# A change to a kernel

A Trainium2 kernel in raw Bass. Each change is traced through the code before it is run; then its result is given, and at the end why.

## The inputs

From the reference program:

~~~python
kernel_name = 'mk_macaron_d1_jaxref_r8_8325b7'
~~~

The reference program's inputs, by name, type and shape:

~~~text
L0_attn_x: float32 [32, 256, 128]
L0_attn_A_log: float32 [128, 16]
L0_attn_B_param: float32 [128, 16]
L0_attn_C_param: float32 [128, 16]
L0_attn_log_dt: float32 [128]
L0_attn_in_w: float32 [256, 128]
L0_attn_in_b: float32 [256]
L0_attn_out_w: float32 [128, 128]
L0_attn_out_b: float32 [128]
L0_attn_ln_g: float32 [128]
L0_attn_ln_b: float32 [128]
L0_ffn_gamma_x: float32 [128]
L0_ffn_gamma_slot: float32 [128]
L0_ffn_slot_embeds: float32 [8, 64, 128]
L0_ffn_w1: float32 [128, 512]
L0_ffn_w2: float32 [512, 128]
~~~

## The kernel

This version passes the check below. Parts that the changes do not touch are left out, as marked.

~~~python
import math
from contextlib import ExitStack
import concourse.bass as bass
from concourse import mybir
F32 = mybir.dt.float32
F32R = mybir.dt.float32r
F16 = mybir.dt.float16
BF16 = mybir.dt.bfloat16
ALU = mybir.AluOpType
ACT = mybir.ActivationFunctionType
AX = mybir.AxisListType.X
P = 128
LN_EPS = 1e-5
RMS_EPS = 1e-12
LOG_A_MIN = math.log(1e-8)
DT_MIN, DT_MAX = 1e-4, 1.0
CLIP = 10.0
HALF = 4096.0
WIDE = 32768.0
SHIFT = math.log(HALF)
ROUND = 2.0 ** -8
def macaron_kernel(nc, x_in, A_log, B_param, C_param, log_dt, in_w, in_b, out_w, out_b,
                   ln_g, ln_b, gamma_x, gamma_slot, slot_embeds, w1, w2, out):
    NB, SEQ, D = x_in.shape
    TT = SEQ // P
    NT = NB * TT
    NS = A_log.shape[1]
    SLOTS = slot_embeds.shape[0] * slot_embeds.shape[1]
    ST = SLOTS // P
    HID = w1.shape[1]
    HT = HID // P
    assert D == P and TT == 2 and ST == 4 and HT == 4 and NB % 2 == 0
    CH = 8
    NCH = D // CH
    RING = 10
    EARLY = 5
    BANKS = 8
    LAG0 = SEQ // 2 - 1
    KP = 384
    XCH = 8
    XB = NB // XCH
    x_dram = x_in.rearrange("b (h p) d -> p (b h) d", p=P)
    out_dram = out.rearrange("b (h p) d -> p (b h) d", p=P)
    resp_dram = nc.dram_tensor("resp_dram", [D, 2, KP], F16, kind="Internal")
    ctx = ExitStack()
    with ctx:
        def sb(name, shape, dt=F32, where=ctx):
            return where.enter_context(nc.sbuf_tensor(name, shape, dt))
        def psum(name, shape):
            return ctx.enter_context(nc.psum_tensor(name, shape, F32))
        def sem(name):
            return ctx.enter_context(nc.semaphore(name))
# ... lines 53 to 75 left out
        rstd = sb("rstd", [P, NT])
        mhalf = sb("mhalf", [P, ST])
        bn6 = sb("bn6", [P, 2, 6])
        bnm = sb("bnm", [P, 2, 6])
# ... lines 80 to 91 left out
        cscale = sb("cscale", [P, 1])
        colmax = sb("colmax", [P, ST], F32)
        ncolmax = sb("ncolmax", [P, ST], BF16)
        ncm = sb("ncm", [P, 2, ST], F32)
        rowmax = sb("rowmax", [P, TT], F32)
        nrowmax = sb("nrowmax", [P, TT], F32)
# ... lines 98 to 105 left out
        hT = sb("hT", [P, HT, SLOTS], F32, ffn)
        E_cTh = sb("E_cTh", [P, 2, ST, SEQ], F16, ffn)
        E_cTl = sb("E_cTl", [P, 2, ST, SEQ], F16, ffn)
        E_c = sb("E_c", [P, TT, SLOTS], F32, ffn)
        sTh = sb("sTh", [P, SLOTS], F32R, ffn)
        sTl = sb("sTl", [P, SLOTS], F32R, ffn)
        slots_n = sb("slots_n", [P, ST, D], F32, ffn)
        xTh = sb("xTh", [P, 2, SEQ], F32R, ffn)
        xTl = sb("xTl", [P, 2, SEQ], F32R, ffn)
        proch = sb("proch", [P, ST, D], F16, ffn)
        procl = sb("procl", [P, ST, D], F16, ffn)
        ffn.close()
        toep_late = sb("toep_late", [P, RING - EARLY, CH, 2, SEQ], F16)
        setup = ExitStack()
        raw_w1 = sb("raw_w1", [P, HID], F32, setup)
        raw_se = sb("raw_se", [P, ST, D], F32, setup)
        raw_in = sb("raw_in", [P, 2, D], F32, setup)
        raw_out = sb("raw_out", [P, D], F32, setup)
# ... lines 124 to 142 left out
        bscale = sb("bscale", [P, 1], F32, setup)
        sq = sb("sq", [P, ST, D], F32, setup)
        ss = sb("ss", [P, ST], F32, setup)
        ms = sb("ms", [P, ST], F32, setup)
        sef = sb("sef", [P, ST], F32, setup)
        se_n = sb("se_n", [P, ST, D], F32, setup)
        w1g = sb("w1g", [P, HID], F32, setup)
        lags = sb("lags", [P, SEQ], F32, setup)
# ... lines 151 to 176 left out
        bankH = psum("bankH", [P, 2, 512])
        bankM = psum("bankM", [P, 2, 512])
        LT = bankT[:, :, :].rearrange("p a (s t) -> p (a s) t", t=SEQ)
        SC = D + 2
# ... lines 181 to 210 left out
        gelu_s = [sem(f"gelu{k}_s") for k in range(HT)]
        proc_ps, proch_s, proc_s = (sem(n) for n in ("proc_ps", "proch_s", "proc_s"))
        out_ps, x_s = sem("out_ps"), sem("x_s")
        mscale_s, rstd_s = sem("mscale_s"), sem("rstd_s")
        xc_s, xm_s, mT_ps, mT_s = (sem(n) for n in ("xc_s", "xm_s", "mT_ps", "mT_s"))
# ... lines 216 to 222 left out
        def steps(eng, body, first, loop_from, loop_to, last):
            for i in range(first, loop_from):
                body(i, i % 2, lambda k, i=i: 0 <= i + k < NB)
            with eng.Fori(0, (loop_to - loop_from) // 2, 1) as j:
                for p in range(2):
                    body(j * 2 + (loop_from + p), (loop_from + p) % 2, lambda k: True)
            for i in range(loop_to, last + 1):
                body(i, i % 2, lambda k, i=i: 0 <= i + k < NB)
        def h_bank(k):
            return (bankH[:, 0, :], bankH[:, 1, :], bankM[:, 0, :], bankH[:, 0, :])[k]
        def i_is(i, n):
            return type(i) is int and i == n
        def tile(t, n=1):
            return x[:, bass.ds(t, n), :]
        FFN1 = dict(first=-3, loop_from=3, loop_to=NB - 3, last=NB + 2)
        FFN2 = dict(first=-4, loop_from=2, loop_to=NB - 4, last=NB - 1)
        def split3(eng, out_ap, ah, al, bh, bl):
            eng.matmul(out_ap, ah, bh, start=True, stop=False)
            eng.matmul(out_ap, ah, bl, start=False, stop=False)
            return eng.matmul(out_ap, al, bh, start=False, stop=True)
        def toep_slot(s):
            return toep_early[:, s, :, :, :] if s < EARLY else toep_late[:, s - EARLY, :, :, :]
        def toeplitz(s, c, part, lag):
            return toep_slot(s)[:, c, part, lag:lag + P]
        def u_part(part, b):
            v = u[:, :, part, :].rearrange("p c (h b) -> p h c b", h=2)
            return v[:, :, :, bass.ds(b, 1)].rearrange("p h c o -> p h (c o)")
        u32 = u[:, :, :, :].rearrange("p c s n -> p (c s n)").bitcast(F32).rearrange("p (c n) -> p c n", n=2 * NB)
        def y_of(c, n):
            return u32[:, bass.ds(c, n), :]
        def conv_bank(g):
            b = (bankH, bankM, bankL, bankT)[g % BANKS // 2]
            return b[:, g % 2, :].rearrange("p (c n) -> p c n", n=2 * NB)
        def conv_chunks(chunk):
            for g in range(NCH):
                chunk(g, g % RING)
        @block.sync
        def _(sp):
            sp.dma_start(raw_se[:, :, :], slot_embeds.rearrange("e t d -> (e t) d")
                         .rearrange("(s p) d -> p s d", p=P)).then_inc(w_se, 16)
            for c in range(XCH):
                sp.dma_start(x[:, c * XB * TT:(c + 1) * XB * TT, :],
                             x_dram[:, c * XB * TT:(c + 1) * XB * TT, :]).then_inc(x_in_s[c], 16)
                if c == 0:
                    sp.dma_start(raw_w1[:, :], w1).then_inc(w_w1, 16)
                    for dst, src in ((Alog, A_log), (Bp, B_param), (Cp, C_param)):
                        sp.dma_start(dst[:, :], src).then_inc(w_ssm, 16)
                    sp.dma_start(ldt[:, :], log_dt.rearrange("(d o) -> d o", o=1)).then_inc(w_ssm, 16)
                    sp.dma_start(raw_w2[:, :, :], w2.rearrange("(k p) d -> p k d", p=P)).then_inc(w_w2, 16)
                if c == 1:
                    sp.dma_start(raw_in[:, :, :], in_w.rearrange("(r p) d -> p r d", p=P)).then_inc(w_io, 16)
                    for r in range(2):
                        sp.dma_start(inb[:, r:r + 1], in_b[r * P:(r + 1) * P].rearrange("(p o) -> p o", o=1))\
                          .then_inc(w_io, 16)
                    sp.dma_start(grow[:, :], ln_g.partition_broadcast(P)).then_inc(w_io, 16)
                    sp.dma_start(brow[:, :], ln_b.partition_broadcast(P)).then_inc(w_io, 16)
                    sp.dma_start(raw_out[:, :], out_w).then_inc(w_io, 16)
                    sp.dma_start(obias[:, :], out_b.partition_broadcast(P)).then_inc(w_io, 16)
            sp.wait_ge(resp_s, 4)
            sp.dma_start(resp_dram[:, :, :], respp[:, :, :]).then_inc(resp_out, 16)
            sp.wait_ge(resp_out, 16)
            sp.wait_ge(mix_set, 1)
            for c in range(NCH):
                s = c % RING
                if EARLY <= c < RING:
                    sp.wait_ge((slots_ps, proc_ps, out_ps)[min(c - EARLY, 2)], NB)
                if c >= RING:
                    sp.wait_ge(conv_ps, c - RING + 1)
                for part in range(2):
                    src = bass.AP(resp_dram, c * CH * 2 * KP + part * KP,
                                  [[1, P], [2 * KP, CH], [1, SEQ]])
                    sp.dma_start(toep_slot(s)[:, :, part, :], src).then_inc(toep_s[s], 16)
            with sp.Fori(0, NB // 2 - 1, 1) as j:
                sp.wait_ge(x_s, j * 2 + (NB + 2))
                sp.dma_start(out_dram[:, bass.ds(j * 4, 4), :], x[:, bass.ds(j * 4, 4), :]).then_inc(stored, 16)
            for b in range(NB - 2, NB):
                sp.wait_ge(x_s, NB + b + 1)
                sp.dma_start(out_dram[:, b * TT:(b + 1) * TT, :], x[:, b * TT:(b + 1) * TT, :]).then_inc(stored, 16)
            sp.wait_ge(stored, 16 * (NB // 2 + 1))
        @block.gpsimd
        def _(pool):
# ... lines 304 to 320 left out
            def link(ins):
                count[0] += 1
                ins.then_inc(pool_seq, 1)
                pool.wait_ge(pool_seq, count[0])
            pool.wait_ge(se_floor, 1)
            pool.tensor_tensor(sef[:, :], ms[:, :], mhalf[:, :], ALU.pow).then_inc(se_scale, 1)
            def decay():
                pool.wait_ge(ssm_exp, 2)
                link(pool.tensor_scalar(dt[:, :], expdt[:, :], DT_MIN, DT_MAX, ALU.max, ALU.min))
                link(pool.tensor_scalar(logA[:, :], expA[:, :], dt[:, 0:1], -1.0, ALU.mult, ALU.mult))
                pool.tensor_scalar(logA[:, :], logA[:, :], LOG_A_MIN, 0.0, ALU.max, ALU.min).then_inc(logA_s, 1)
            def w1_parts():
                pool.wait_ge(w_w1, 32)
                link(pool.tensor_tensor(w1g[:, :], raw_w1[:, :], gxcol[:, :].to_broadcast([P, HID]), ALU.mult))
                pool.wait_ge(w1h_s, 1)
                pool.tensor_tensor(w1l[:, :], w1g[:, :], w1h[:, :].bitcast(F32), ALU.subtract).then_inc(w1_s, 1)
# ... lines 337 to 349 left out
            def response(q):
                n = NS // 4
                pool.wait_ge(powers_s, (q + 1) * n)
                mine = powers[:, q * n:(q + 1) * n, :]
                link(pool.tensor_tensor(mine, mine, cb[:, q * n:(q + 1) * n].unsqueeze(2).to_broadcast([P, n, SEQ]),
                                        ALU.mult))
                while n > 1:
                    n //= 2
                    link(pool.tensor_tensor(mine[:, 0:n, :], mine[:, 0:n, :], mine[:, n:2 * n, :], ALU.add))
                if q > 0:
                    so_far = powers[:, 0, :] if q == 1 else resp[:, :]
                    link(pool.tensor_tensor(resp[:, :], so_far, mine[:, 0, :], ALU.add))
            def response_parts():
                pool.memset(respp[:, :, 0:LAG0], 0.0).then_inc(resp_s, 1)
                pool.memset(respp[:, :, LAG0 + SEQ:KP], 0.0).then_inc(resp_s, 1)
                pool.tensor_copy(respp[:, 0, LAG0:LAG0 + SEQ], resp[:, :]).then_inc(resp_s, 1)
                pool.wait_ge(resp_s, 3)
                pool.tensor_tensor(respp[:, 1, LAG0:LAG0 + SEQ], resp[:, :], respp[:, 0, LAG0:LAG0 + SEQ],
                                   ALU.subtract).then_inc(resp_s, 1)
            def centred(dst, b, done, value):
                t = b * TT
                pool.tensor_tensor(dst, tile(t, TT), nmean[:, bass.ds(t, TT)].unsqueeze(2).to_broadcast([P, TT, D]),
                                   ALU.add).then_inc(done, 1)
                pool.wait_ge(done, value)
            def ffn_scale(base, i, par, has):
                if has(3):
                    pool.wait_ge(var_s, i + (base + 4))
                    pool.tensor_tensor(scale_x[:, 1 - par, :], floor_var[:, 1 - par, :], mhalf[:, 0:TT], ALU.pow)\
                        .then_inc(scale_s, 1)
            def xn_parts(base, i, par, has):
                if has(2):
                    pool.wait_ge(xn_s, i + (base + 3))
                    if has(0):
                        pool.wait_ge(slots_ps, i + (base + 1))
                    pool.tensor_tensor(xnh[:, par, :, 0:D], xn[:, par, :, :],
                                       zero[:, :].unsqueeze(2).to_broadcast([P, TT, D]), ALU.add).then_inc(xnh_s, 1)
                    pool.wait_ge(xnh_s, i + (base + 3))
                    pool.tensor_tensor(xnl[:, par, :, :], xn[:, par, :, :], xnh[:, par, :, 0:D], ALU.subtract)\
                        .then_inc(xnp_s, 1)
# ... lines 389 to 422 left out
            def residual(i, has):
                c = i + 4
                if has(3):
                    pool.wait_ge(upd_s, c)
                centred(res[:, :, :], c, rc_s, i + 5)
                pool.tensor_tensor(res2[:, :, :], res[:, :, :],
                                   rstd[:, bass.ds(c * TT, TT)].unsqueeze(2).to_broadcast([P, TT, D]),
                                   ALU.mult).then_inc(res_s, 1)
                pool.wait_ge(res_s, i + 5)
                pool.tensor_tensor(resb[:, :, :], res2[:, :, :], obias[:, :].unsqueeze(1).to_broadcast([P, TT, D]),
                                   ALU.add).then_inc(resb_s, 1)
# ... lines 434 to 454 left out
        def _(act):
# ... lines 456 to 458 left out
            act.wait_ge(w_se, 16)
            for s in range(ST):
                e = act.activation(sq[:, s, :], raw_se[:, s, :], ACT.Square, accum_out=ss[:, s:s + 1])
            e.then_inc(se_sum, 1)
# ... lines 463 to 475 left out
            def second_half(base, i):
                act.wait_ge(sT_ps, i + (base + 1))
                act.activation(sTh[:, :], bankM[:, 0, :], ACT.Copy).then_inc(sTh_s, 1)
                for k in range(HT):
                    act.wait_ge(h_ps[k], i + (base + 1))
                    act.activation(hT[:, k, :], h_bank(k), ACT.Gelu).then_inc(gelu_s[k], 1)
            def combine_weights(base, i, nxt):
                act.wait_ge(nrmax_s, i + (base + 2))
                for t in range(TT):
                    act.activation(E_c[:, t, :], bankL[:, t, :], ACT.Exp, bias=nrowmax[:, t:t + 1],
                                   accum_out=rowsum[:, nxt, t:t + 1]).then_inc(Ec_s[t], 1)
            def parts(base, i, nxt, has):
# ... lines 488 to 492 left out
                if has(0):
                    act.wait_ge(proc_ps, i + (base + 1))
                    act.activation(proch[:, :, :].rearrange("p s d -> p (s d)"), bankH[:, 1, :], ACT.Copy)\
                       .then_inc(proch_s, 1)
                if has(1):
                    for t in range(TT):
                        act.activation(E_d[:, t, :], bankL[:, t, :], ACT.Exp).then_inc(Ed_s[t], 1)
            def transposed_weights(base, i, nxt):
                act.wait_ge(EcT_ps, i + (base + 2))
                act.activation(E_cTh[:, nxt, :, :], LT, ACT.Copy, scale=HALF).then_inc(EcTh_s, 1)
                act.wait_ge(rslot_s, i + (base + 2))
                for s in range(2):
                    e = act.activation(slots_n[:, 2 + s, :], slot_ps[:, 1, s, 0:D], ACT.Copy, scale=rslot[:, 1, s:s + 1])
                e.then_inc(slots_s[1], 1)
            def body1(i, par, has):
# ... lines 508 to 515 left out
                if has(-2):
                    uz = bankM[:, 0, :].rearrange("p (h r c) -> p h r c", h=2, r=2)
                    act.wait_ge(uz_ps, i - 1)
                    act.activation(u_part(0, i - 2), uz[:, :, 0, :], ACT.Copy).then_inc(uh_s, 1)
# ... lines 520 to 526 left out
            def body2(i, par, has):
                if has(0):
                    second_half(NB, i)
                if has(1):
                    combine_weights(NB, i, 1 - par)
                if has(4):
                    act.wait_ge(ygT_ps, i + 5)
                    act.activation(mT[:, 0:SEQ], bankH[:, 0, 0:SEQ], ACT.Copy).then_inc(ygT_s, 1)
                parts(NB, i, 1 - par, has)
                if has(1):
                    transposed_weights(NB, i, 1 - par)
            steps(act, body1, **FFN1)
            act.sem_inc(y_s, BANKS)
            def take_y(g, s):
                act.wait_ge(conv_ps, g + 1)
                act.activation(y_of(g * CH, CH), conv_bank(g), ACT.Copy).then_inc(y_s, 1)
# ... lines 543 to 545 left out
        def _(dve):
            count = [0]
            def link(ins):
                count[0] += 1
                ins.then_inc(dve_seq, 1)
                dve.wait_ge(dve_seq, count[0])
# ... lines 552 to 561 left out
            dve.tensor_tensor(se_n[:, :, :], raw_se[:, :, :],
                              gslot[:, :].unsqueeze(1).to_broadcast([P, ST, D]), ALU.mult).then_inc(se_row, 1)
            dve.wait_ge(se_sum, 1)
            dve.tensor_scalar(ms[:, :], ss[:, :], 1.0 / D, RMS_EPS * RMS_EPS / D, ALU.mult, ALU.max).then_inc(se_floor, 1)
            def slots_scale():
                dve.wait_ge(se_row, 1)
                dve.wait_ge(se_scale, 1)
                for s in range(ST):
                    e = dve.tensor_scalar(se_n[:, s, :], se_n[:, s, :], sef[:, s:s + 1], None, ALU.mult)
                e.then_inc(se_row, 1)
            def slots_parts():
                dve.wait_ge(seT_ps, 1)
                link(dve.tensor_copy(seh[:, :], bankH[:, 0, :]))
                dve.tensor_tensor(sel[:, :], bankH[:, 0, :], seh[:, :].bitcast(F32), ALU.subtract).then_inc(se_s, 1)
            def in_rows():
                dve.wait_ge(w_io, 112)
                link(dve.tensor_tensor(inw[:, :, :], raw_in[:, :, :],
                                       brow[:, :].unsqueeze(1).to_broadcast([P, 2, D]), ALU.mult))
                link(dve.reduce_sum(bias[:, :], inw[:, :, :], AX))
                link(dve.tensor_tensor(bias[:, :], bias[:, :], inb[:, :], ALU.add))
                link(dve.tensor_tensor(inw[:, :, :], raw_in[:, :, :],
                                       grow[:, :].unsqueeze(1).to_broadcast([P, 2, D]), ALU.mult))
                link(dve.tensor_tensor(insq[:, 0, :], inw[:, 0, :], inw[:, 0, :], ALU.mult))
                link(dve.reduce_sum(n2[:, :], insq[:, 0, :], AX))
                dve.tensor_scalar(n2[:, :], n2[:, :], float(D) * 1.01, 1e-30, ALU.mult, ALU.max).then_inc(n2_s, 1)
# ... lines 587 to 592 left out
                                              op0=ALU.mult, op1=ALU.add))
                link(dve.tensor_scalar(ubound[:, :], ubound[:, :], 1.0 / HALF, None, ALU.mult))
                link(dve.reciprocal(rub[:, :], ubound[:, :]))
                link(dve.tensor_scalar(inw[:, 0, :], inw[:, 0, :], rub[:, 0:1], None, ALU.mult))
                link(dve.tensor_scalar(bias[:, 0:1], bias[:, 0:1], rub[:, 0:1], None, ALU.mult))
                dve.wait_ge(cbs_s, 1)
                dve.tensor_scalar(oscale[:, :], ubound[:, :], cbs[:, 0:1], None, ALU.mult).then_inc(in_row, 1)
            def in_parts():
                dve.wait_ge(inT_ps, 1)
                dve.tensor_copy(brep[:, :], bankH[:, 0, 0:2 * D]).then_inc(bias_s, 1)
                dve.tensor_copy(inT[:, :], bankM[:, 0, 0:2 * D])
                dve.tensor_scalar(outT[:, :], bankM[:, 0, 2 * D:3 * D], oscale[:, 0:1], None, ALU.mult)\
                   .then_inc(inT_s, 1)
            def bias_parts():
                dve.wait_ge(bias_s, 1)
                link(dve.tensor_copy(binh[:, :], brep[:, :]))
                link(dve.tensor_tensor(brep[:, :], brep[:, :], binh[:, :].bitcast(F32), ALU.subtract))
                dve.tensor_copy(binh[64:P, :], brep[64:P, :]).then_inc(mix_set, 1)
            def proc_bound():
                dve.wait_ge(bound_ps, 1)
                link(dve.reduce_max(w2max[:, :], bankH[:, 1, 0:D], AX))
                link(dve.tensor_tensor(b2[:, :], w2max[:, :], bankH[:, 1, D:D + 1], ALU.mult))
                dve.tensor_scalar(b2[:, :], b2[:, :], D * 1.01 / (WIDE * WIDE), 1e-30, ALU.mult, ALU.max)\
                   .then_inc(b2_s, 1)
            def w2_scale():
                dve.wait_ge(rb_s, 1)
                dve.wait_ge(w_w2, 16)
                dve.tensor_scalar(w2s[:, :, :], raw_w2[:, :, :], rb[:, 0:1], None, ALU.mult).then_inc(w2_s, 1)
                link(dve.reciprocal(bscale[:, :], rb[:, :]))
                link(dve.tensor_scalar(cscale[:, :], bscale[:, :], 0.5 / HALF, None, ALU.mult))
            def silu_z(i):
                z_b = z[:, :, bass.ds(i - 3, 1), :].rearrange("p h o c -> p h (o c)")
                dve.wait_ge(e_s, i - 2)
                dve.tensor_scalar(upd[:, :, :], sig[:, :, :], 1.0, None, ALU.add).then_inc(e1_s, 1)
                dve.wait_ge(e1_s, i - 2)
                dve.reciprocal(rsig[:, :, :], upd[:, :, :]).then_inc(sig_s, 1)
                dve.wait_ge(sig_s, i - 2)
                dve.wait_ge(zc_s, i - 2)
                dve.tensor_tensor(z_b, z_b, rsig[:, :, :], ALU.mult).then_inc(z_s, 1)
            def negate_rowmax(base, i):
                dve.wait_ge(rmax_s, i + (base + 2))
                dve.tensor_scalar(nrowmax[:, :], rowmax[:, :], -1.0, None, ALU.mult).then_inc(nrmax_s, 1)
            def ffn_body(base, i, par, has):
                first = base == 0
                nxt = 1 - par
                if has(1):
                    if first and has(-1):
                        dve.wait_ge(x_s, i)
                    if not first and has(3):
                        dve.wait_ge(mixed, i + 4)
                    dve.wait_ge(L_ps, i + (base + 2))
                    dve.reduce_max(rowmax[:, :], bankL[:, :, :], AX).then_inc(rmax_s, 1)
                    ahead = i_is(i, -1)
                    if ahead:
                        negate_rowmax(base, i)
                    dve.wait_ge(LT_ps, i + (base + 2))
                    dve.reduce_max(colmax[:, :], LT, AX).then_inc(cmax_s, 1)
                    if not ahead:
                        negate_rowmax(base, i)
                    dve.wait_ge(cmax_s, i + (base + 2))
                    for k, slack in enumerate((ROUND, -ROUND)):
                        e = dve.tensor_scalar(ncm[:, k, :], colmax[:, :], -1.0 - slack, SHIFT, ALU.mult, ALU.add)
                    e.then_inc(ncm_s, 1)
                    dve.wait_ge(ncm_s, i + (base + 2))
                    dve.tensor_tensor(ncolmax[:, :], ncm[:, 0, :], ncm[:, 1, :], ALU.min).then_inc(ncmax_s, 1)
                elif first and has(-1):
                    dve.wait_ge(x_s, i)
                elif not first and has(3):
                    dve.wait_ge(mixed, i + 4)
                if first and i_is(i, 1):
                    in_scale()
                if has(2):
                    dve.wait_ge(xT_ps, i + (base + 3))
                    dve.tensor_copy(xTh[:, par, :], bankM[:, 1, 0:SEQ]).then_inc(xTh_s, 1)
                    dve.wait_ge(xTh_s, i + (base + 3))
                    dve.tensor_tensor(xTl[:, par, :], bankM[:, 1, 0:SEQ], xTh[:, par, :].bitcast(F32),
                                      ALU.subtract).then_inc(xT_s, 1)
                if first and i_is(i, -2):
                    slots_parts()
                if first and i_is(i, -1):
                    proc_bound()
                if has(3):
                    if first and type(i) is int and (i + 3) % XB == 0:
                        dve.wait_ge(x_in_s[(i + 3) // XB], 16)
                    if first and i_is(i, 2):
                        for c in range((i + 3) // XB + 1, XCH):
                            dve.wait_ge(x_in_s[c], 16)
                    for t in range(TT):
                        e = dve.bn_stats(bn6[:, t, :], tile((i + 3) * TT + t).rearrange("p o d -> p (o d)"))
                    e.then_inc(bn_s, 1)
                again = first and has(-1)
                if again:
                    for t in range(TT):
                        e = dve.bn_stats(bnm[:, t, :], tile((i - 1) * TT + t).rearrange("p o d -> p (o d)"))
                    e.then_inc(mbn_s, 1)
                if first and i_is(i, 0):
                    in_rows()
                if first and i_is(i, 2):
                    bias_parts()
                draining = type(i) is int and i >= NB
                if first and has(-3) and not draining:
                    silu_z(i)
                if has(3):
                    dve.wait_ge(bn_s, i + (base + 4))
                if again:
                    dve.wait_ge(mbn_s, i)
                if has(0):
                    dve.wait_ge(proch_s, i + (base + 1))
                    dve.tensor_tensor(procl[:, :, :].rearrange("p s d -> p (s d)"), bankH[:, 1, :],
                                      proch[:, :, :].rearrange("p s d -> p (s d)"), ALU.subtract).then_inc(proc_s, 1)
                if has(1):
                    for t in range(TT):
                        dve.wait_ge(Ed_s[t], i + (base + 2))
                        e = dve.tensor_tensor(E_dl[:, t, :], E_d[:, t, :], E_dh[:, t, :], ALU.subtract)
                    e.then_inc(Edl_s, 1)
                if has(3):
                    for t in range(TT):
                        e = dve.bn_aggr(mean_var[:, nxt, t, :], bn6[:, t, :])
                    e.then_inc(mv_s, 1)
                if again:
                    for t in range(TT):
                        e = dve.bn_aggr(new_mv[:, t, :], bnm[:, t, :])
                    e.then_inc(mag_s, 1)
                if has(3):
                    dve.wait_ge(mv_s, i + (base + 4))
                    dve.tensor_scalar(floor_var[:, nxt, :], mean_var[:, nxt, :, 1],
                                      LN_EPS * RMS_EPS * RMS_EPS / D, None, ALU.max).then_inc(var_s, 1)
                if again:
                    dve.wait_ge(mag_s, i)
                    if has(-3) and not has(3):
                        dve.wait_ge(rstd_s, i - 2)
                    dve.tensor_scalar(mix_var[:, 0, nxt, :], new_mv[:, :, 1], 1.0 + LN_EPS, LN_EPS * LN_EPS,
                                      ALU.mult, ALU.add)
                    dve.tensor_scalar(mix_var[:, 1, nxt, :], new_mv[:, :, 1], LN_EPS, None, ALU.add).then_inc(mvar_s, 1)
                    dve.tensor_scalar(nmean[:, bass.ds((i - 1) * TT, TT)], new_mv[:, :, 0], -1.0, None, ALU.mult)\
                       .then_inc(mvar_s, 1)
                if first and i_is(i, 1):
                    in_parts()
                if first and has(-3) and draining:
                    silu_z(i)
                side = not first and has(4)
                if first and has(-2):
                    uz = bankM[:, 0, :].rearrange("p (h r c) -> p h r c", h=2, r=2)
                    dve.wait_ge(uh_s, i - 1)
                    dve.wait_ge(zc_s, i - 1)
                    dve.tensor_tensor(u_part(1, i - 2), uz[:, :, 0, :], u_part(0, i - 2), ALU.subtract).then_inc(u_s, 1)
                if side:
                    dve.wait_ge(resb_s, i + 5)
                    dve.wait_ge(o_ps, i + 5)
                    dve.tensor_tensor(upd[:, :, :], bankM[:, 0, 0:SEQ].rearrange("p (h d) -> p h d", h=2),
                                      resb[:, :, :], ALU.add).then_inc(upd_s, 1)
                if has(1):
                    dve.wait_ge(slots_ps, i + (base + 2))
                    dve.reciprocal(rslot[:, :, :], slot_ps[:, :, :, D]).then_inc(rslot_s, 1)
                    dve.wait_ge(Ec_s[TT - 1], i + (base + 2))
                    dve.reciprocal(rrow[:, :], rowsum[:, nxt, :]).then_inc(rrow_s, 1)
                    dve.wait_ge(rslot_s, i + (base + 2))
                    dve.tensor_tensor(slots_n[:, 0:2, :], slot_ps[:, 0, :, 0:D],
                                      rslot[:, 0, :].unsqueeze(2).to_broadcast([P, 2, D]), ALU.mult)\
                       .then_inc(slots_s[0], 1)
                if has(1):
                    dve.wait_ge(EcTh_s, i + (base + 2))
                    dve.scalar_tensor_tensor(out=E_cTl[:, nxt, :, :], in0=LT, scalar=HALF, in1=E_cTh[:, nxt, :, :],
                                             op0=ALU.mult, op1=ALU.subtract).then_inc(EcT_s, 1)
                    dve.wait_ge(sTh_s, i + (base + 2))
                    dve.tensor_tensor(sTl[:, :], bankM[:, 0, :], sTh[:, :].bitcast(F32), ALU.subtract).then_inc(sT_s, 1)
                if side:
                    dve.wait_ge(upd_s, i + 5)
                    dve.tensor_scalar(updc[:, :, :], upd[:, :, :], CLIP, -CLIP, ALU.min, ALU.max).then_inc(updc_s, 1)
                if first and i_is(i, -1):
                    w2_scale()
                if has(1):
                    dve.wait_ge(rrow_s, i + (base + 2))
                    dve.tensor_scalar(hrrow[:, nxt, :], rrow[:, :], cscale[:, 0:1], None, ALU.mult).then_inc(hrrow_s, 1)
                if side:
                    dve.wait_ge(updc_s, i + 5)
                    dve.tensor_tensor(tile((i + 4) * TT, TT), tile((i + 4) * TT, TT), updc[:, :, :], ALU.add)\
                       .then_inc(mixed, 1)
                if first and i_is(i, -3):
                    slots_scale()
                if has(3):
                    dve.wait_ge(scale_s, i + (base + 4))
                    for t in range(TT):
                        e = dve.tensor_scalar(xn[:, nxt, t, 0:D].unsqueeze(1), tile((i + 3) * TT + t),
                                              mean_var[:, nxt, t, 0:1], scale_x[:, nxt, t:t + 1],
                                              ALU.subtract, ALU.mult)
                    e.then_inc(xn_s, 1)
                if has(0):
                    dve.wait_ge(hrrow_s, i + (base + 1))
                    dve.wait_ge(out_ps, i + (base + 1))
                    for t in range(TT):
                        n = i * TT + t
                        e = dve.scalar_tensor_tensor(out=tile(n), in0=bankM[:, 1, t * D:(t + 1) * D].unsqueeze(1),
                                                     scalar=hrrow[:, par, t:t + 1], in1=tile(n),
                                                     op0=ALU.mult, op1=ALU.add)
                    e.then_inc(x_s, 1)
            steps(dve, lambda i, par, has: ffn_body(0, i, par, has), **FFN1)
            steps(dve, lambda i, par, has: ffn_body(NB, i, par, has), **FFN2)
        @block.tensor
        def _(pe):
            def combine(par, t):
                dst = bankM[:, 1, t * D:(t + 1) * D]
                for s in range(ST):
                    eh, el = (m[:, par, s, t * P:(t + 1) * P] for m in (E_cTh, E_cTl))
                    pe.matmul(dst, eh, proch[:, s, :], start=(s == 0), stop=False)
                    pe.matmul(dst, eh, procl[:, s, :], start=False, stop=False)
                    e = pe.matmul(dst, el, proch[:, s, :], start=False, stop=(s == ST - 1))
                return e
            def set_up_slots():
                pe.wait_ge(se_row, 2)
                for s in range(ST):
                    e = pe.transpose(bankH[:, 0, s * P:(s + 1) * P], se_n[:, s, :], ident[:, :])
                e.then_inc(seT_ps, 1)
                pe.wait_ge(ones_s, 1)
                pe.wait_ge(wsum_s, 2)
                for k in range(HT):
                    pe.matmul(bankH[:, 1, 0:D], ones[:, :], w2sq[:, k, :], start=(k == 0), stop=(k == HT - 1))
                pe.matmul(bankH[:, 1, D:D + 1], ones[:, :], w1sum[:, :], start=True, stop=True).then_inc(bound_ps, 1)
            def set_up_mixer():
                pe.wait_ge(in_row, 1)
                pe.wait_ge(w_io, 112)
                for r in range(2):
                    pe.transpose(bankM[:, 0, r * D:(r + 1) * D], inw[:, r, :], ident[:, :])
                    pe.matmul(bankH[:, 0, r * D:(r + 1) * D], bias[:, r:r + 1].to_broadcast([P, P]), ident[:, :],
                              start=True, stop=True)
                pe.transpose(bankM[:, 0, 2 * D:3 * D], raw_out[:, :], ident[:, :]).then_inc(inT_ps, 1)
            def logits_begin(base, i, nxt):
                pe.wait_ge(xT_s, i + (base + 2))
                if base == 0 and i_is(i, -1):
                    pe.wait_ge(se_s, 1)
                pe.matmul(bankL[:, 0, :], xTh[:, nxt, 0:P], seh[:, :], start=True, stop=False)
            def logits_end(base, i, par, has):
                nxt = 1 - par
                pe.matmul(bankL[:, 0, :], xTh[:, nxt, 0:P], sel[:, :], start=False, stop=False)
                pe.matmul(bankL[:, 0, :], xTl[:, nxt, 0:P], seh[:, :], start=False, stop=True)
                split3(pe, bankL[:, 1, :], xTh[:, nxt, P:SEQ], xTl[:, nxt, P:SEQ], seh[:, :], sel[:, :])\
                    .then_inc(L_ps, 1)
                if has(0):
                    pe.wait_ge(EcT_s, i + (base + 1))
                for s in range(ST):
                    e = pe.matmul(LT[:, s, :], seh[:, s * P:(s + 1) * P], xTh[:, nxt, :], start=True, stop=True)
                e.then_inc(LT_ps, 1)
            def ffn_body(base, i, par, has):
                first = base == 0
                nxt = 1 - par
                side = has(-2) if first else has(4)
                n_side = i - 1 if first else i + 5
                if has(1):
                    logits_begin(base, i, nxt)
                if has(0):
                    if first and i_is(i, 2):
                        pe.wait_ge(inT_s, 1)
                    if first and has(-3):
                        pe.wait_ge(u_s, i - 2)
                    if not first:
                        pe.wait_ge(upd_s, min(i + 4, NB) if type(i) is int else i + 4)
                    for s in range(ST):
                        if s % 2 == 0:
                            pe.wait_ge(slots_s[s // 2], i + (base + 1))
                        e = pe.transpose(bankM[:, 0, s * P:(s + 1) * P], slots_n[:, s, :], ident[:, :])
                    e.then_inc(sT_ps, 1)
                if has(1):
                    logits_end(base, i, par, has)
                if has(0):
                    pe.wait_ge(sT_s, i + (base + 1))
                    if first and i_is(i, 0):
                        pe.wait_ge(w1_s, 1)
                        pe.wait_ge(w2_s, 1)
                    for k in range(HT):
                        if k == 3:
                            pe.wait_ge(gelu_s[0], i + (base + 1))
                        split3(pe, h_bank(k), w1h[:, k * P:(k + 1) * P], w1l[:, k * P:(k + 1) * P],
                               sTh[:, :], sTl[:, :]).then_inc(h_ps[k], 1)
                if has(2):
                    pe.wait_ge(xn_s, i + (base + 3))
                    if has(-1):
                        pe.wait_ge(x_s, i + base)
                    if has(1):
                        pe.wait_ge(xT_s, i + (base + 2))
                    for t in range(TT):
                        e = pe.transpose(bankM[:, 1, t * P:(t + 1) * P], xn[:, par, t, :], ident[:, :])
                    e.then_inc(xT_ps, 1)
                if first and i_is(i, -2):
                    set_up_slots()
                if has(0):
                    for k in range(2):
                        pe.wait_ge(gelu_s[1 + k], i + (base + 1))
                        project(k)
                if side:
                    if has(0):
                        pe.wait_ge(gelu_s[3], i + (base + 1))
                    if first:
                        pe.wait_ge(xm_s, n_side)
                        for t in range(TT):
                            pe.transpose(bankH[:, 0, t * P:(t + 1) * P], xm[:, t, :], ident[:, :])
                            e = pe.transpose(bankH[:, 0, SEQ + t * P:SEQ + (t + 1) * P], xm[:, t, :], flip[:, :])
                        e.then_inc(mT_ps, 1)
                    else:
                        pe.wait_ge(yg_s, n_side)
                        for t in range(TT):
                            e = pe.transpose(bankH[:, 0, t * P:(t + 1) * P], yg[:, t, :], ident[:, :])
                        e.then_inc(ygT_ps, 1)
                def less_colmax(t):
                    pe.wait_ge(Ec_s[t], i + (base + 2))
                    pe.wait_ge(ncmax_s, i + (base + 2))
                    for s in range(ST):
                        e = pe.matmul(bankL[:, t, s * P:(s + 1) * P], ncolmax[:, s:s + 1].to_broadcast([P, P]),
                                      identb[:, :], start=False, stop=True, skip_group_check=True)
                    e.then_inc(Ld_ps[t], 1)
                if has(0):
                    pe.wait_ge(gelu_s[3], i + (base + 1))
                    project(2)
                for t in range(TT):
                    if has(1):
                        less_colmax(t)
                    if has(0):
                        e = project(3, range(t, 1 + t * (ST - 1)))
                if has(0):
                    e.then_inc(proc_ps, 1)
                if has(1):
                    if first and i_is(i, 1):
                        set_up_mixer()
                    for s in range(ST):
                        for t in range(TT):
                            e = pe.transpose(LT[:, s, t * P:(t + 1) * P], E_c[:, t, s * P:(s + 1) * P], ident[:, :])
                    e.then_inc(EcT_ps, 1)
                if side and first:
                    pe.wait_ge(mT_s, n_side)
                    if i_is(i, 2):
                        pe.wait_ge(mix_set, 1)
                        pe.wait_ge(ones_s, 2)
                    if not has(0):
                        pe.wait_ge(u_s, i - 2)
                    for t in range(TT):
                        dst = bankM[:, 0, t * 2 * D:(t + 1) * 2 * D]
                        pe.matmul(dst, oneh[:, :], binh[:, :], start=True, stop=False, skip_group_check=True)
                        pe.matmul(dst[:, 0:D], mT[:, SEQ + t * P:SEQ + (t + 1) * P], inT[:, 0:D],
                                  start=False, stop=True, skip_group_check=True)
                        e = pe.matmul(dst[:, D:2 * D], mT[:, t * P:(t + 1) * P], inT[:, D:2 * D],
                                      start=False, stop=True, skip_group_check=True)
                    e.then_inc(uz_ps, 1)
                if side and not first:
                    pe.wait_ge(ygT_s, n_side)
                    if not has(0) and has(3):
                        pe.wait_ge(upd_s, i + 4)
                    for t in range(TT):
                        e = pe.matmul(bankM[:, 0, t * D:(t + 1) * D], mT[:, t * P:(t + 1) * P], outT[:, :],
                                      start=True, stop=True)
                    e.then_inc(o_ps, 1)
                def slots_passes(parts, tiles, first_pass, last_pass):
                    for s in tiles:
                        dst = slot_ps[:, s // 2, s % 2, :]
                        for n, (ed, xp, cols) in enumerate(parts):
                            for t in range(TT):
                                e = pe.matmul(dst[:, 0:cols], ed[:, t, s * P:(s + 1) * P], xp[:, nxt, t, :],
                                              start=(first_pass and s % 2 == 0 and n == 0 and t == 0),
                                              stop=(last_pass and t == TT - 1), skip_group_check=True)
                    return e
                if has(1):
                    pe.wait_ge(Edh_s, i + (base + 2))
                    pe.wait_ge(xnp_s, i + (base + 2))
                    if first and i_is(i, -1):
                        pe.wait_ge(b2_s, 1)
                    if first and i_is(i, 1):
                        pe.wait_ge(bias_s, 1)
                    if side:
                        pe.wait_ge(mT_s if first else ygT_s, n_side)
                    hi = ((E_dh, xnh, D + 1), (E_dh, xnl, D))
                    slots_passes(hi, (0, 1), True, False)
                    if has(0):
                        pe.wait_ge(proc_s, i + (base + 1))
                    slots_passes(hi, (2, 3), True, False)
                if has(0):
                    pe.wait_ge(proc_s, i + (base + 1))
                    if has(2):
                        pe.wait_ge(xT_s, i + (base + 3))
                    combine(par, 0)
                if has(1):
                    pe.wait_ge(Edl_s, i + (base + 2))
                    slots_passes(((E_dl, xnh, D + 1),), range(ST), False, True).then_inc(slots_ps, 1)
                if has(0):
                    combine(par, 1).then_inc(out_ps, 1)
            def project(k, tiles=range(ST)):
                for s in tiles:
                    e = pe.matmul(bankH[:, 1, s * D:(s + 1) * D], hT[:, k, s * P:(s + 1) * P], w2s[:, k, :],
                                  start=(k == 0 and s == 0), stop=(k == HT - 1), skip_group_check=True)
                return e
            pe.wait_ge(consts, 11)
            steps(pe, lambda i, par, has: ffn_body(0, i, par, has), **FFN1)
            pe.wait_ge(u_s, NB)
            pe.wait_ge(x_s, NB)
            def convolve(g, s):
                pe.wait_ge(toep_s[s], g // RING * 32 + 32)
                pe.wait_ge(y_s, g + 1)
                for c in range(CH):
                    dst = conv_bank(g)[:, c, :]
                    uc = u[:, bass.ds(g * CH + c, 1), :, :]
                    uh = uc[:, :, 0, :].rearrange("p o n -> p (o n)")
                    ul = uc[:, :, 1, :].rearrange("p o n -> p (o n)")
                    near = [toeplitz(s, c, part, 0) for part in range(2)]
                    far = [toeplitz(s, c, part, P) for part in range(2)]
                    pe.matmul(dst, near[0], uh, start=True, stop=False, skip_group_check=True)
                    pe.matmul(dst, near[0], ul, start=False, stop=False, skip_group_check=True)
                    pe.matmul(dst, near[1], uh, start=False, stop=False, skip_group_check=True)
                    pe.matmul(dst[:, NB:], far[0], uh[:, 0:NB], start=False, stop=False, skip_group_check=True)
                    pe.matmul(dst[:, NB:], far[0], ul[:, 0:NB], start=False, stop=False, skip_group_check=True)
                    e = pe.matmul(dst[:, NB:], far[1], uh[:, 0:NB], start=False, stop=True, skip_group_check=True)
                e.then_inc(conv_ps, 1)
            conv_chunks(convolve)
            steps(pe, lambda i, par, has: ffn_body(NB, i, par, has), **FFN2)
_INS = ['L0_attn_x', 'L0_attn_A_log', 'L0_attn_B_param', 'L0_attn_C_param', 'L0_attn_log_dt', 'L0_attn_in_w',
        'L0_attn_in_b', 'L0_attn_out_w', 'L0_attn_out_b', 'L0_attn_ln_g', 'L0_attn_ln_b', 'L0_ffn_gamma_x',
        'L0_ffn_gamma_slot', 'L0_ffn_slot_embeds', 'L0_ffn_w1', 'L0_ffn_w2']
def kernel(**inputs):
    import numpy as _np
    import concourse.bacc as _bacc
    from concourse import mybir as _mybir
    from concourse.bass_utils import run_bass_kernel_spmd as _run
    nc = _bacc.Bacc("TRN2", target_bir_lowering=False, num_devices=1)
    arrays, args = {}, []
    for name in _INS:
        a = _np.ascontiguousarray(inputs[name])
        arrays[f"in_{name}"] = a
        args.append(nc.dram_tensor(f"in_{name}", a.shape, _mybir.dt.from_np(a.dtype), kind="ExternalInput").ap())
    args.append(nc.dram_tensor("out_x", inputs['L0_attn_x'].shape, _mybir.dt.from_np(_np.dtype("float32")),
                               kind="ExternalOutput").ap())
    macaron_kernel(nc, *args)
    return _run(nc, [arrays], core_ids=[0]).results[0]["out_x"]
~~~

## The check

Each version is built for the chip and then run in the instruction-level simulator with its race detector on. The run must end, and the outputs must be finite and agree with the reference within bounds. A version can fail by a data race, a semaphore race, a deadlock, NaN or inf, wrong values, a read of memory that it has not written, or a refusal by the build. The simulator fills memory that was never written with NaN and refuses most reads of bytes that still belong to an earlier tile. The race detector takes semaphore waits and drains, with what follows from them, as order. Queue order serves between TensorE's matmuls and transposes, except in the row-tile case below; on another engine it does not order a compute instruction's write after an earlier compute instruction's read, whatever the distance. It also counts as data races, when nothing orders them, two engines on one PSUM bank and 32-partition quadrant, reads included; two matmuls from different row tiles of one tiling mode into one bank and quadrant; and two Pool instructions in which different Q7 cores both read or both write the same 16 partitions, the cores being counted from each operand's start partition. A wait on an engine's compute instruction covers its earlier compute instructions. Most reads of SBUF or PSUM bytes last written under another tensor's name are refused, padding included.

## Change 1, to the kernel above

~~~diff
--- before.py
+++ after.py
@@ -790,13 +790,15 @@
             steps(dve, lambda i, par, has: ffn_body(NB, i, par, has), **FFN2)
         @block.tensor
         def _(pe):
-            def combine(par, t):
-                dst = bankM[:, 1, t * D:(t + 1) * D]
+            def combine_hi(par, t):
                 for s in range(ST):
-                    eh, el = (m[:, par, s, t * P:(t + 1) * P] for m in (E_cTh, E_cTl))
-                    pe.matmul(dst, eh, proch[:, s, :], start=(s == 0), stop=False)
-                    pe.matmul(dst, eh, procl[:, s, :], start=False, stop=False)
-                    e = pe.matmul(dst, el, proch[:, s, :], start=False, stop=(s == ST - 1))
+                    for n, m in enumerate((E_cTh, E_cTl)):
+                        pe.matmul(bankM[:, 1, t * D:(t + 1) * D], m[:, par, s, t * P:(t + 1) * P], proch[:, s, :],
+                                  start=(s == 0 and n == 0), stop=False)
+            def combine_lo(par, t):
+                for s in range(ST):
+                    e = pe.matmul(bankM[:, 1, t * D:(t + 1) * D], E_cTh[:, par, s, t * P:(t + 1) * P],
+                                  procl[:, s, :], start=False, stop=(s == ST - 1))
                 return e
             def set_up_slots():
                 pe.wait_ge(se_row, 2)
@@ -963,15 +965,20 @@
                         pe.wait_ge(proc_s, i + (base + 1))
                     slots_passes(hi, (2, 3), True, False)
                 if has(0):
-                    pe.wait_ge(proc_s, i + (base + 1))
                     if has(2):
                         pe.wait_ge(xT_s, i + (base + 3))
-                    combine(par, 0)
+                    else:
+                        pe.wait_ge(x_s, i + base)
+                    pe.wait_ge(proch_s, i + (base + 1))
+                    combine_hi(par, 0)
+                    pe.wait_ge(proc_s, i + (base + 1))
+                    combine_lo(par, 0)
                 if has(1):
                     pe.wait_ge(Edl_s, i + (base + 2))
                     slots_passes(((E_dl, xnh, D + 1),), range(ST), False, True).then_inc(slots_ps, 1)
                 if has(0):
-                    combine(par, 1).then_inc(out_ps, 1)
+                    combine_hi(par, 1)
+                    combine_lo(par, 1).then_inc(out_ps, 1)
             def project(k, tiles=range(ST)):
                 for s in tiles:
                     e = pe.matmul(bankH[:, 1, s * D:(s + 1) * D], hT[:, k, s * P:(s + 1) * P], w2s[:, k, :],
~~~

### Trace

1. The diff, hunk by hunk.
 - Hunk 1: `combine` splits into `combine_hi` (for each s, `E_cTh` then `E_cTl` against `proch`) and `combine_lo` (for each s, `E_cTh` against `procl`). The destination stays `bankM[:, 1, t*D:(t+1)*D]`.
 - Hunk 2a: `pe.wait_ge(proc_s, ...)` moves from before the combine to between the two halves of tile 0. A `proch_s` wait is added before the high half, and an `else` branch adds an `x_s` wait at `i + base` when `has(2)` is false.
 - Hunk 2b: the tile 1 combine becomes `combine_hi(par, 1)` and then `combine_lo(par, 1).then_inc(out_ps, 1)`.

2. Sum and flags. The old code issued, per s, eh·proch, eh·procl and el·proch, which is 12 matmuls over ST=4. The new high half issues 8 and the low half 4, so the same 12 products go into the same 128 columns. `start` is true only for s=0, n=0, the first matmul issued for each t, and `stop` falls on the last low matmul. The Trainium skill says a first matmul clears the written-bits of the whole 2 KiB bank, so does the `start` of t=1 hurt columns 0:128? By then `combine_lo(par, 0)` has issued its last matmul, and clearing touches bits, not data. Between the two halves of tile 0 there is only a wait. Between tile 0 and tile 1 the `E_dl` passes write `slot_ps`, not this bank. Only the rounding order differs. Operands are F16 by F16 into F32 PSUM, the same pairs as before, and the one returned instruction that is used comes from `combine_lo`.

3. Callers. The tensor block is printed in full, and `combine(` has no caller left in it. `combine_hi` returns nothing and nothing uses its value.

4. `bankM[:, 1]`, trips with `has(2)`. The high half may now start before `proc_s`. Who else touches this bank? VectorE copies it into `xTh` and `xTl` (the latter increments `xT_s`), and reads it at the tail of the previous trip (`x_s`). At i=0, base 0: the PE waits `xT_s` ≥ 3, and VectorE reaches 3 on trip 0 after both reads of the tile at i+2. At a middle trip i=10: the transposes wait `x_s` ≥ 10, which is trip 9's residual, and the combine waits `xT_s` ≥ 13. Both readers are ordered ahead, so moving `proc_s` loses nothing here.

5. The same bank without `has(2)`, at i=NB-2 and NB-1. Here the old `proc_s` wait carried the order: VectorE's `procl` of trip i follows its residual of trip i-1. Is that lost? The `else` branch waits `x_s` ≥ i+base. VectorE increments `x_s` once per trip with `has(0)`, so after trip i-1 it stands at base+i. At i=NB-1, base=NB, the wait is 2NB-1, which trip NB-2 supplies. The `bankM[:, 1]` reads of the last `xT` belong to trip NB-3, whose combine already waited on `xT_s`. The new wait therefore replaces exactly the lost edge.

6. First reads of the operands in the high half.
 - `proch`: ScalarE writes it with `.then_inc(proch_s, 1)` once per trip with `has(0)`, giving base+i+1 after trip i. The PE waits for that value, so the writer is covered.
 - `E_cTl[:, par]`: VectorE writes it on trip i-1 and then increments `EcT_s` to base+i+1. With `has(1)`, `logits_end` waits for that count. At i=NB-1 there is no `logits_end`, and `proc_s` used to help. Does anything else order it? The PE waits `sT_s` ≥ i+base+1 before the `h` matmuls; VectorE increments that on trip i-1 with the `sTl` subtraction, which follows `E_cTl` on its queue. A wait on an engine's compute instruction covers its earlier compute instructions, so it is ordered.
 - `E_cTh[:, par]`: ScalarE writes it and VectorE waited `EcTh_s` before reading it, so the same chain reaches the PE.

7. `procl` in the low half. For t=0 a `proc_s` ≥ i+base+1 wait stands directly before it. For t=1 the same wait is earlier in the PE queue. With `has(1)` it was already waited before the (2, 3) slot passes.

8. Overwrites after the reads. ScalarE rewrites `proch` on trip i+1 only after `proc_ps` at i+base+2, which the PE posts after this trip's matmuls; the Trainium skill states that matmuls complete in program order. VectorE rewrites `procl` after its own `out_ps` wait of trip i, and `out_ps` sits on the last low matmul of tile 1. The `E_cTh`/`E_cTl` slot `par` is rewritten on trip i+1 behind `EcT_ps`, later still on the PE.

9. `bankH[:, 1]`. VectorE now reads it for `procl` while the PE runs the high half. The PE writes `bankM[:, 1]` then, another bank. The next PE write of `bankH[:, 1]` is behind the kept `proc_s` wait.

10. Overlay with `toep_late`. The DMAs into late slots wait on `slots_ps`, `proc_ps` or `out_ps` at NB. Where each `ffn` tensor falls depends partly on left-out lines 98 to 105. Hunk 2b leaves `out_ps` on the last combine matmul, and every matmul that preceded each of the three increments still precedes it: slot passes and tile 0 before `slots_ps`, `project` before `proc_ps`.

11. Can the waits deadlock? `proch_s` needs `proc_ps`, already posted by the PE this trip, and `proc_s` already depended on `proch_s`. The `x_s` value needs `out_ps` of trip i-1, also posted, and VectorE reaches it before its `procl` of trip i, so it is weaker than the `proc_s` wait that follows. ScalarE's `parts` is partly left out, but its `proch` step was already required. No new edge runs backwards. Each semaphore has one incrementing engine in printed code and no clear, so the new thresholds can be met in one way only.

12. Weighing. Nothing found breaks order, values or build. The riskiest new access is the high-half write to `bankM[:, 1]` in the last two trips before `proc_s`, closed by `pe.wait_ge(x_s, i + base)`; next is the `E_cTl` read at NB-1, closed by the `sT_s` wait. The forecast is a pass.

Verdict before the run: it passes the check (chance of passing: 93 in 100).

### Result

The version passed the check.

## Why change 1 passed

A near version failed with a data race:

~~~text
PsumBankConflict: PSUM bank conflict (core 0): PE WRITE(bankM) and the earlier DVE READ(bankM) both use PSUM bank 7, partitions 0-31, and nothing orders them: the earlier instruction is DVE instruction #1195 and engine PE is only synchronized with DVE instructions through #1192.
[cut]
~~~

From that version to this one:

~~~diff
--- before.py
+++ after.py
@@ -968,4 +968,6 @@
                     if has(2):
                         pe.wait_ge(xT_s, i + (base + 3))
+                    else:
+                        pe.wait_ge(x_s, i + base)
                     pe.wait_ge(proch_s, i + (base + 1))
                     combine_hi(par, 0)
~~~

The place most easily broken is the first high-half matmul into `bankM[:, 1]` on the last trip, NB-1, which has neither `has(1)` nor `has(2)`. VectorE's residual of the previous trip reads that bank (`in0=bankM[:, 1, t * D:(t + 1) * D]`) and then increments `x_s`. On trips with `has(2)`, `xT_s` orders the PE behind it. On the last two trips the old order came through `proc_s`: VectorE increments it with `procl`, later on its queue than that residual. On trip NB-2 `has(1)` still holds, and the kept `proc_s` wait before the (2, 3) slot passes keeps that order. On trip NB-1 the only `proc_s` wait now stands behind `combine_hi`, so the high half needs its own edge: `pe.wait_ge(x_s, i + base)`, a count that trip i-1 supplies.

The near version differs only by the missing `else` branch. Its message names a PE write of bankM against an earlier DVE read, on bank 7, partitions 0-31, with the PE synchronized with DVE only through #1192 while the read is #1195. That read is likely the residual's `scalar_tensor_tensor`, and the write the high half's first matmul; the message prints neither line. `proch_s` comes from ScalarE and, in the printed lines, brings no VectorE progress as late as the residual. The rule is the check's own, that two engines on one bank and quadrant must be ordered; the Trainium skill's PSUM page states the same hazard for the chip.

The trace in hindsight. The forecast was right. Step 5 decided it: it named the order lost with `proc_s` on trip NB-1 and the `x_s` edge that replaces it; the near version's failure agrees. Recounted: 12 products per tile split 8 and 4; after trip i-1 `x_s` stands at base+i; at i=NB-1, base=NB, the wait is 2NB-1. All hold. Steps 4, 5, 9 and 12 are too wide: wherever `has(0)` and `has(1)` both hold, which covers every combine trip with `has(2)` and trip NB-2, the PE still waits `proc_s` before the (2, 3) slot passes, as step 7 says. So the high half can run ahead of `proc_s` only on trip NB-1, and trip NB-2 lost no order. The verdict does not depend on this. Step 10 rested partly on left-out lines, step 11 on the partly left-out `parts`. The pass settles their open doubts, overlay order and deadlock, for the simulator only; the chip was not run.

To carry over. When a wait is moved later so that matmuls can start early, list every reader of their PSUM bank that the wait also ordered, and check the drain trips, where a conditional wait such as the one under `has(2)` is absent.
